# A change to a kernel

A Trainium2 kernel in Tile for eight cores. Each change is traced through the code before it is run; then its result is given, and at the end why.

## The inputs

From the reference program:

~~~python
kernel_name = 'mk_early_fusion_d1_tok_img2048_r4_1f2298'
~~~

The reference program's inputs, by name, type and shape, before any split over the cores:

~~~text
x: bfloat16 [8, 256, 64, 2]
txt: bfloat16 [8, 128, 512]
L0_tok_log_dt: bfloat16 [256]
L0_tok_log_w_real: bfloat16 [256, 64]
L0_tok_w_imag: bfloat16 [256, 64]
L0_attn_W_to_kv: bfloat16 [128, 512]
L0_attn_W_compress: bfloat16 [64, 128]
L0_attn_ln_gamma: bfloat16 [64]
L0_attn_ln_beta: bfloat16 [64]
L0_attn_W_q_comp: bfloat16 [64, 64]
L0_attn_W_kv_comp: bfloat16 [128, 64]
L0_attn_W_comp2lat: bfloat16 [128, 64]
L0_attn_W_out_res: bfloat16 [512, 128]
L0_attn_b_out_res: bfloat16 [512]
L0_ffn_gate_weight: bfloat16 [8, 512]
L0_ffn_gate_w: bfloat16 [8, 352, 512]
L0_ffn_up_w: bfloat16 [8, 352, 512]
L0_ffn_down_w: bfloat16 [8, 512, 352]
L0_ffn_sh_gate_w: bfloat16 [704, 512]
L0_ffn_sh_up_w: bfloat16 [704, 512]
L0_ffn_sh_down_w: bfloat16 [512, 704]
~~~

## The kernel

This version passes the check below. Parts that the changes do not touch are left out, as marked.

~~~python
import math
import ml_dtypes
import numpy as np
from concourse import mybir
BF = mybir.dt.bfloat16
F32 = mybir.dt.float32
AF = mybir.ActivationFunctionType
ALU = mybir.AluOpType
AX = mybir.AxisListType
GROUPS = [list(range(8))]
ALL = ("core_a", "core_b", "hbm")
T = 384
TOK = 256
HS = 32
D = 512
F = 352
FS = 704
NE = 8
MAGIC = 12582912.0
def input_shard_spec():
    return {
        "x": (None, ALL, None, None),
# ... lines 23 to 33 left out
def _bf(a):
    return np.ascontiguousarray(np.asarray(a, np.float32)).astype(ml_dtypes.bfloat16)
# ... lines 36 to 77 left out
CB = {}
# ... lines 79 to 82 left out
CBW = _o
def kernel(tc, ins, outs):
# ... lines 85 to 87 left out
    C = {k: nc.inline_tensor(v, name="cst_" + k) for k, v in _consts().items()}
    LNEXP = "natural_log_exp_and_others"
    with tc.sbuf_pool(name="sb", bufs=1) as sb, tc.psum_pool(name="ps", bufs=8) as pp:
        sa_cm = tc.tile_pool(name="sa", bufs=1)
        sa = sa_cm.__enter__()
        def st(shape, dt, name):
            return sb.tile(shape, dt, name=name)
        def sx(shape, dt, name, tag=None):
            return sa.tile(shape, dt, name=name, tag=tag or name)
        def ps(name, dt=F32, cols=None):
            cols = cols or (512 if dt == F32 else 1024)
            return pp.tile([128, cols], dt, name=name, tag="ps")
# ... lines 100 to 107 left out
        A = sx([98, 128], BF, "A")
# ... lines 109 to 137 left out
        K_ = {n: cbt[:, a:b] for n, (a, b) in CB.items()}
# ... lines 139 to 147 left out
        wc2 = sx([128, 64], BF, "wc2")
# ... lines 149 to 151 left out
        wo = st([65, 512], BF, "wo")
# ... lines 153 to 155 left out
        with tc.manual_schedule(engines={mybir.EngineType.PE, mybir.EngineType.Activation, mybir.EngineType.DVE, mybir.EngineType.Pool}):
# ... lines 157 to 160 left out
            dtp = sx([32, 1], F32, "dtp")
            dve.tensor_scalar(out=dtp[:], in0=dt_[:], scalar1=1.0 / (2 * math.pi), scalar2=None, op0=ALU.mult)
            def dup(ap, n=32):
                return ap.unsqueeze(2).to_broadcast([n, 64, 2])
            def dd(ap):
                return ap.rearrange("p (n r) -> p n r", r=2)
            S_ = sx([64, 128], BF, "S_")
            sg = sx([32, 64], F32, "sg")
            sh_ = sx([32, 64], BF, "sh_")
            dve.tensor_scalar(out=sg[:], in0=wr[:], scalar1=dt_[:, 0:1], scalar2=None, op0=ALU.mult)
            dve.tensor_copy(out=sh_[:], in_=sg[:])
            act.copy(out=dd(S_[0:32, :]), in_=dup(sh_[:]))
            dve.tensor_tensor(out=dd(S_[32:64, :]), in0=dup(sg[:]), in1=dup(sh_[:]), op=ALU.subtract)
            ph = sx([32, 64], F32, "ph")
            hi = sx([32, 64], BF, "hi")
            r1 = sx([32, 64], F32, "r1")
            mid = sx([32, 64], BF, "mid")
            dve.tensor_scalar(out=ph[:], in0=wim[:], scalar1=dtp[:, 0:1], scalar2=None, op0=ALU.mult)
            dve.tensor_copy(out=hi[:], in_=ph[:])
            act.copy(out=dd(A[0:32, :]), in_=dup(hi[:]))
            dve.tensor_tensor(out=r1[:], in0=ph[:], in1=hi[:], op=ALU.subtract)
            dve.tensor_copy(out=mid[:], in_=r1[:])
            act.copy(out=dd(A[32:64, :]), in_=dup(mid[:]))
            dve.tensor_tensor(out=dd(A[64:96, :]), in0=dup(r1[:]), in1=dup(mid[:]), op=ALU.subtract)
            sga, sgk = ps("sga"), ps("sgk")
            pe.matmul(sga[:, 0:512], lhsT=S_[:], rhs=kx[0:64, 0, 0:512], start=True, stop=True)
            pe.matmul(sgk[:, 0:288], lhsT=S_[:], rhs=kx[0:64, 0, 512:800], start=True, stop=True)
            xa = [ps("xa0"), ps("xa1")]
            xk = [ps("xk0"), ps("xk1")]
            for j in range(2):
                pe.matmul(xa[j][:, 0:512], lhsT=A[:], rhs=kx[:, j, 0:512], start=True, stop=True)
            for j in range(2):
                pe.matmul(xk[j][:, 0:288], lhsT=A[:], rhs=kx[:, j, 512:800], start=True, stop=True)
            mg = sx([128, 24, HS], BF, "mg")
            mgo = sx([128, HS], F32, "mgo")
# ... lines 196 to 202 left out
            dve.tensor_tensor(out=w2[:, 1], in0=wim[0:32], in1=wim[0:32], op=ALU.mult)
            dve.tensor_tensor(out=w2[:, 0], in0=w2[:, 0], in1=w2[:, 1], op=ALU.add)
            dve.reciprocal(out=w2[:, 1], in_=w2[:, 0])
            Rr = sx([128, 2, 800], F32, "Rr", "rg")
            t2 = sx([128, 2, 800], F32, "t2")
            act.activation(out=Rr[:, 1, 0:512], in_=xa[1][:, 0:512], func=AF.Copy, bias=MAGIC)
            act.activation(out=Rr[:, 1, 512:800], in_=xk[1][:, 0:288], func=AF.Copy, bias=MAGIC)
            act.preload_act_table(AF.Sin)
            for (x, a, b) in ((xa, 0, 512), (xk, 512, 800)):
                dve.tensor_scalar(out=Rr[:, 0, a:b], in0=x[0][:, 0:b - a], scalar1=MAGIC, scalar2=None, op0=ALU.add)
                for j in range(2):
                    dve.scalar_tensor_tensor(out=t2[:, j, a:b], in0=Rr[:, j, a:b], scalar=MAGIC, in1=x[j][:, 0:b - a],
                                             op0=ALU.subtract, op1=ALU.subtract)
            SGU = st([128, 8, 768], BF, "SGU")
            pool.memset(SGU[:, :, FS:768], 0.0)
            SGUv = SGU[:, :, 0:FS].rearrange("p k (r f) -> p k r f", r=NE)
            GT = st([128, 4, NE, F], BF, "GT")
            UT = st([128, 4, NE, F], BF, "UT")
            DT = st([128, 8, 28, 64], BF, "DT")
            o512 = st([128, 128], BF, "o512")
            pool.memset(o512[:], 1.0 / 512)
            sq64 = st([128, 64], BF, "sq64")
            pool.memset(sq64[0:64, :], 1.0 / 64)
            pool.memset(sq64[64:128, :], -1.0 / 64)
            mneg = st([128, 128], BF, "mneg")
            pool.memset(mneg[64:128, :], -1.0 / 64)
            SE = math.sqrt(1e-5)
            scv = st([128, 1], F32, "scv")
            pool.memset(scv[0:64, :], 1.0)
            pool.memset(scv[64:128, :], SE)
            e10 = st([128, 2], F32, "e10")
            pool.memset(e10[:, 0:1], 1e-10)
            pool.memset(e10[:, 1:2], 1e-5)
            vv = st([128, 3, 128], BF, "vv")
            oT = st([65, T], BF, "oT")
            ch = st([65, T], BF, "ch")
            wccA = st([128, 4, 128], BF, "wccA")
            pool.memset(wccA[:, :, 64:128], 1.0 / 512)
            dt_o = st([128, 28, 64], BF, "dt_o")
            pool.memset(dt_o[64:128, 27, :], 0.0)
            rw = sx([32, 64], F32, "rw")
            pool.tensor_scalar(out=rw[:], in0=w2[:, 1], scalar1=-1.0, scalar2=None, op0=ALU.mult)
            pool.tensor_tensor(out=nat[:, 0], in0=dup(wr[0:32]), in1=dup(rw[:]), op=ALU.mult)
            pool.tensor_tensor(out=nat[:, 1], in0=dup(wim[0:32]), in1=dup(rw[:]), op=ALU.mult)
            xd = sx([128, 2, 2, 64, 2], BF, "xd")
            for t in range(2):
                for r in range(2):
                    pool.tensor_scalar(out=xd[:, t, r], in0=xs[:, t, :, r].unsqueeze(2).to_broadcast([128, 64, 2]),
                                       scalar1=2.0, scalar2=None, op0=ALU.mult)
            s_ = sx([128, 2, 24, HS], BF, "s_", "stu")
            so = sx([128, 2, HS], F32, "so")
            sf = s_[:].rearrange("p j l h -> p j (l h)")
            SC = -2 * math.pi
# ... lines 256 to 260 left out
            wps = ps("wps", BF)
            for j, src in enumerate((sg_n, su_n)):
                for k in range(4):
                    o = 88 * (4 * j + k)
                    pe.transpose(wps[:, o:o + 88], src[:, 128 * k:128 * k + 128], ident[0:88, 0:88])
            gt_o = sx([128, 4, F], BF, "gt_o")
            ut_o = sx([128, 4, F], BF, "ut_o")
            wpg = []
            for src in (wg_n, wu_n):
                for kk in range(2):
                    wp = ps("wp", BF)
                    wpg.append(wp)
                    for k2 in range(2):
                        k = 2 * kk + k2
                        for a, n in ((0, 128), (1, 128), (2, 96)):
                            pe.transpose(wp[:, F * k2 + 128 * a:F * k2 + 128 * a + n],
                                         src[0:n, a, 128 * k:128 * k + 128], ident[0:n, 0:n])
            def gu_out(dst, q):
                act.copy(out=dst[:, 2 * (q % 2):2 * (q % 2) + 2, :], in_=wpg[q][:, 0:2 * F].rearrange("p (k f) -> p k f", k=2))
            dnf = dn_n[:].rearrange("p e f -> p (e f)")
            def dt_mm(j0, j1):
                wp = ps("wpd", BF)
                for j in range(j0, j1):
                    n = 64 if j == 27 else 128
                    s__ = dnf[:, 128 * j:128 * j + 128] if j < 22 else sd_n[:, 128 * (j - 22):128 * (j - 22) + n]
                    pe.transpose(wp[0:n, 64 * (j - j0):64 * (j - j0) + 64], s__, ident[0:64, 0:64])
                return wp
            def dt_out(wp, base, j0, j1):
                je = min(j1, 27)
                act.copy(out=dt_o[:, j0:je, :].rearrange("p a b -> p (a b)"), in_=wp[:, 64 * (j0 - base):64 * (je - base)])
                if j1 == 28:
                    act.copy(out=dt_o[0:64, 27, :], in_=wp[0:64, 64 * (27 - base):64 * (28 - base)])
            wpd1 = dt_mm(14, 28)
            cps = ps("cps", BF)
            for t in range(2):
                for r in range(2):
                    pe.transpose(cps[:, 256 * r + 128 * t:256 * r + 128 * t + 128], xd[:, t, r].rearrange("p n d -> p (n d)"), ident[:])
            cb = sx([128, 2, 8, HS], BF, "cb")
            act.copy(out=cb[:].rearrange("p a b c -> p (a b c)"), in_=cps[:, 0:512])
            act.copy(out=sgu_o[:].rearrange("p a b -> p (a b)"), in_=wps[:, 0:704])
            gu_out(gt_o, 0)
            gu_out(gt_o, 1)
            tg = sx([128, 2, 24, HS], BF, "tg")
            dve.tensor_tensor(out=tg[:, :, 0:16], in0=s_[:, :, 0:16], in1=mg[:, 0:16].unsqueeze(1).to_broadcast([128, 2, 16, HS]), op=ALU.mult)
# ... lines 305 to 308 left out
            kvm = sx([128, 1], F32, "kvm")
            act.activation(out=kvj[:], in_=wkv[:], func=AF.Copy, scale=-1.0 / D, accum_out=kvm[:])
            kvb = sx([128, 1], BF, "kvb")
            act.copy(out=kvb[:], in_=kvm[:])
            wtp = ps("wtp")
            pe.matmul(wtp[:, 0:64], lhsT=wcp[:], rhs=K_["cm"][0:64], start=True, stop=True)
            wcpT = sx([128, 64], BF, "wcpT")
            act.copy(out=wcpT[:], in_=wtp[:, 0:64])
            hx = st([128, 4, 128], BF, "hx")
            txp = ps("txp", BF)
            for k in range(4):
                pe.transpose(txp[:, 128 * k:128 * k + 128], txn[:, 128 * k:128 * k + 128], ident[:])
            wsp = ps("wsp")
            for k in range(4):
                o = slice(128 * k, 128 * k + 128)
                pe.matmul(wsp[:, o], lhsT=ident[:], rhs=wkv[:, o], start=True, stop=False)
                pe.matmul(wsp[:, o], lhsT=wor[:, k, :], rhs=ident[:], start=False, stop=True)
            gu_out(ut_o, 2)
            act.copy(out=hx[:].rearrange("p k t -> p (k t)"), in_=txp[:, 0:512])
            wccp = ps("wccp")
            for k in range(4):
                pe.matmul(wccp[:, 64 * k:64 * k + 64], lhsT=wkv[:, 128 * k:128 * k + 128], rhs=wcpT[:], start=True, stop=False)
                pe.matmul(wccp[:, 64 * k:64 * k + 64], lhsT=kvb[:].to_broadcast([128, 128]), rhs=wcpT[:], start=False, stop=True)
            gu_out(ut_o, 3)
            act.copy(out=wccA[:, :, 0:64], in_=wccp[:, 0:256].rearrange("p (a b) -> p a b", a=4))
            dt_out(wpd1, 14, 14, 28)
            hsq2 = st([128, 512], BF, "hsq2")
            act.activation(out=hsq2[:], in_=hx[:].rearrange("p k t -> p (k t)"), func=AF.Square, scale=SE)
            wsum = sx([128, 512], BF, "wsum")
            wsr = sx([128, 1], F32, "wsr")
            wsb = sx([128, 1], BF, "wsb")
            one = sx([128, 2, HS], F32, "one")
            dve.tensor_tensor(out=one[:], in0=so[:], in1=mgo[:].unsqueeze(1).to_broadcast([128, 2, HS]), op=ALU.mult)
            dve.tensor_scalar(out=one[:, 0], in0=one[:, 0], scalar1=-1.0, scalar2=None, op0=ALU.add)
            e2a = sx([128, 8, 8, HS], BF, "e2a")
            e2b = sx([128, 8, 8, HS], BF, "e2b", "eg")
            def outer(e, dst, j, a0, a1):
                n = a1 - a0
                e.tensor_tensor(out=dst[:, a0:a1], in0=tg[:, j, a0:a1].unsqueeze(2).to_broadcast([128, n, 8, HS]),
                                in1=tg[:, j, 8:16].unsqueeze(1).to_broadcast([128, n, 8, HS]), op=ALU.mult)
            PA, PE2 = 2, 3
            outer(pool, e2a, 0, 0, PE2)
            outer(pool, e2b, 1, 0, PE2)
            with tc.collective(replica_groups=GROUPS, shared_outs=[SGUv, GT[:, 0:2]], sems=2, stream="w0") as cc:
                for i, (o_, i_) in enumerate(((SGUv, sgu_o[:]), (GT[:, 0:2], gt_o[:, 0:2]))):
                    inc = cc.remote_dma_broadcast_einops(o_, i_, remote_sem=cc.sems[i], repeat="R p k f -> S p k R f")
                    cc.wait_inc(cc.sems[i], inc, acquire=[o_])
            outer(dve, e2a, 0, PE2, 8)
            outer(dve, e2b, 1, PE2, 8)
            pool.tensor_tensor(out=e2a[:, 0:PE2], in0=e2a[:, 0:PE2], in1=e2b[:, 0:PE2], op=ALU.add)
            dve.tensor_tensor(out=tg[:, :, 16:24], in0=s_[:, :, 16:24], in1=mg[:, 16:24].unsqueeze(1).to_broadcast([128, 2, 8, HS]), op=ALU.mult)
            iw = sx([128, 2, HS], F32, "iw")
# ... lines 361 to 365 left out
            dve.tensor_tensor(out=qq[:, 0], in0=tm[:, 0, 0], in1=tm[:, 1, 1], op=ALU.subtract)
            dve.tensor_tensor(out=qq[:, 1], in0=tm[:, 0, 1], in1=tm[:, 1, 0], op=ALU.add)
            dve.tensor_tensor(out=e2a[:, PE2:8], in0=e2a[:, PE2:8], in1=e2b[:, PE2:8], op=ALU.add)
            tu = sx([128, 2, 2, 8, HS], BF, "tu", "stu")
            for y in range(2):
# ... lines 371 to 373 left out
            dve.tensor_tensor(out=uv[:, 0], in0=tu[:, 0, 0], in1=tu[:, 1, 1], op=ALU.subtract)
            dve.tensor_tensor(out=uv[:, 1], in0=tu[:, 0, 1], in1=tu[:, 1, 0], op=ALU.add)
            g1 = sx([128, 8, 8, HS], BF, "g1", "rg")
            g2 = sx([128, 8, 8, HS], BF, "g2", "eg")
            def gprod(e, dst, j, k0, k1, h0, h1):
                n = k1 - k0
                sh = [128, n, 8, h1 - h0]
                e.tensor_tensor(out=dst[:, k0:k1, :, h0:h1], in0=cb[:, j, :, h0:h1].unsqueeze(1).to_broadcast(sh),
                                in1=uv[:, j, k0:k1, h0:h1].unsqueeze(2).to_broadcast(sh), op=ALU.mult)
            snd = sx([128, 8, 4, HS], BF, "snd")
            e2f = e2a[:].rearrange("p a b h -> p (a b) h")
            g1v = g1[:].rearrange("p (k s) c h -> p s k c h", s=2)
            def g_half(hh):
                h0, h1 = 16 * hh, 16 * hh + 16
                gprod(pool, g2, 1, 0, PA, h0, h1)
                gprod(dve, g1, 0, 0, 8, h0, h1)
                gprod(dve, g2, 1, PA, 8, h0, h1)
                pool.tensor_tensor(out=g1[:, 0:PA, :, h0:h1], in0=g1[:, 0:PA, :, h0:h1], in1=g2[:, 0:PA, :, h0:h1], op=ALU.subtract)
                dve.tensor_tensor(out=g1[:, PA:8, :, h0:h1], in0=g1[:, PA:8, :, h0:h1], in1=g2[:, PA:8, :, h0:h1], op=ALU.subtract)
            def kp_half(hh):
                h0 = 16 * hh
                kp = ps("kp%d" % hh)
                for h in range(16):
                    for s in range(2):
                        pe.matmul(kp[64 * s:64 * s + 64, 32 * h:32 * h + 32], lhsT=e2f[:, :, h0 + h],
                                  rhs=g1v[:, s, :, :, h0 + h], start=True, stop=True)
                kps.append(kp)
            kps = []
            def snd_half(hh):
                src = kps[hh][:].rearrange("p (h k c) -> p c k h", h=16, k=4)
                if hh == 0:
                    dve.tensor_copy(out=snd[:, :, :, 0:16], in_=src)
                else:
                    dve.tensor_copy(out=snd[:, 0:4, :, 16:32], in_=src[:, 0:4])
                    act.copy(out=snd[:, 4:8, :, 16:32], in_=src[:, 4:8])
            qk = st([128, 3, T], BF, "qk")
            mt = st([128, T], BF, "mt")
            def hpart(k, lo, n):
                if lo >= TOK:
                    return hx[:, k, lo - TOK:lo - TOK + n]
                return rcv[:, lo // HS:(lo + n) // HS, k, :]
            def norm_qkv(lo):
                n = 128
                sl_ = slice(lo, lo + n)
# ... lines 418 to 421 left out
                if lo >= TOK:
                    hv = [hsq2[:, 128 * k:128 * k + 128] for k in range(4)]
                else:
                    hsq = st([128, 512], BF, "hsq%d" % i)
                    hq = hsq[:].rearrange("p (r k h) -> p r k h", r=4, k=4)
# ... lines 427 to 433 left out
                if lo >= TOK:
                    act.copy(out=mt[64:128, sl_], in_=ccp[64:128, 0:n])
                yield
                vp = ps("vp")
                for k in range(4):
                    pe.matmul(vp[0:64, 0:n], lhsT=o512[:, 0:64], rhs=hv[k], start=(k == 0), stop=False)
                pe.matmul(vp[0:64, 0:n], lhsT=sq64[:], rhs=sq[:], start=False, stop=True)
                yield
                lnv = st([64, n], F32, "lnv%d" % i)
# ... lines 443 to 445 left out
                if lo < TOK:
                    act.copy(out=mt[64:128, sl_], in_=ccp[64:128, 0:n])
                yield
                dve.tensor_tensor(out=ch[0:64, sl_], in0=ccp[0:64, 0:n], in1=srs[:], op=ALU.mult)
                yield
                qp = ps("qp")
                for j in range(3):
                    pe.matmul(qp[:, n * j:n * j + n], lhsT=wqkv[:, 128 * j:128 * j + 128], rhs=ch[:, sl_], start=True, stop=True)
                pe.matmul(qp[:, 384:448], lhsT=ch[:, sl_], rhs=wqkv[:, 384:448], start=True, stop=True)
                dve.tensor_tensor(out=qk[:, 0:3, sl_], in0=qp[:, 0:384].rearrange("p (j t) -> p j t", j=3),
                                  in1=K_["cs3"].rearrange("p (j t) -> p j t", j=3)[:, :, sl_], op=ALU.mult)
                yield
                act.copy(out=vv[:, i, 0:64], in_=qp[:, 384:448])
                yield
            def adv(g, n):
                for _ in range(n):
                    next(g)
            tx = norm_qkv(TOK)
            n0 = norm_qkv(0)
            n1 = norm_qkv(128)
            next(tx)
            g_half(0)
            kp_half(0)
            next(tx)
            g_half(1)
            pool.memset(ch[64:65, :], 1.0)
            pool.memset(oT[64:65, :], 1.0)
            pool.memset(vv[:, :, 64:128], 1.0)
            wom = sx([65, 1], F32, "wom")
            woc = st([65, 512], BF, "woc")
            dve.tensor_reduce(out=wom[64:65], in_=wo[64:65, :], axis=AX.X, op=ALU.add)
            dve.tensor_scalar(out=wom[64:65], in0=wom[64:65], scalar1=-1.0 / D, scalar2=None, op0=ALU.mult)
            dve.tensor_scalar(out=woc[64:65, :], in0=wo[64:65, :], scalar1=wom[64:65, 0:1], scalar2=None, op0=ALU.add)
            snd_half(0)
            act.activation(out=wsum[:], in_=wsp[:], func=AF.Copy, accum_out=wsr[:])
            act.copy(out=wsb[:], in_=wsr[:])
            act.preload_act_table_set(LNEXP)
            wqg = sx([64, 65], BF, "wqg")
            wkg = sx([128, 65], BF, "wkg")
            wj = sx([128, 2, 64], F32, "wj")
            wjs = sx([128, 2], F32, "wjs")
            for j, (n, w, g) in enumerate(((64, wq, wqg), (128, wkvc, wkg))):
                dve.tensor_tensor(out=g[:, 0:64], in0=w[:], in1=gb[0:n, 0], op=ALU.mult)
                dve.tensor_tensor(out=wj[0:n, j], in0=w[:], in1=gb[0:n, 1], op=ALU.mult)
            for j, (n, g) in enumerate(((64, wqg), (128, wkg))):
                dve.tensor_reduce(out=wjs[0:n, j:j + 1], in_=wj[0:n, j], axis=AX.X, op=ALU.add)
            for j, (n, g) in enumerate(((64, wqg), (128, wkg))):
                dve.tensor_copy(out=g[:, 64:65], in_=wjs[0:n, j:j + 1])
            kp_half(1)
            snd_half(1)
            next(tx)
            next(tx)
            rcv = st([128, 8, 4, HS], BF, "rcv")
            with tc.collective(replica_groups=GROUPS, shared_outs=[rcv[:]], sems=1, stream="tok") as cc:
                inc = cc.remote_dma_broadcast_einops(
                    rcv[:].rearrange("p r k h -> p r (k h)"), snd[:].rearrange("p c k h -> p c (k h)"),
                    remote_sem=cc.sems[0], rearrange="R p S f -> S p R f")
                cc.wait_inc(cc.sems[0], inc, acquire=[rcv[:]])
            with tc.collective(replica_groups=GROUPS, shared_outs=[GT[:, 2:4], UT[:], DT[:, :, 14:28]], sems=3, stream="w1") as cc:
                for i, (o_, i_, pat) in enumerate((
                        (GT[:, 2:4], gt_o[:, 2:4], "R p k f -> S p k R f"),
                        (UT[:], ut_o[:], "R p k f -> S p k R f"),
                        (DT[:, :, 14:28].rearrange("p r j h -> p r (j h)"), dt_o[:, 14:28].rearrange("p j h -> p (j h)"), "R p f -> S p R f"))):
                    inc = cc.remote_dma_broadcast_einops(o_, i_, remote_sem=cc.sems[i], repeat=pat)
                    cc.wait_inc(cc.sems[i], inc, acquire=[o_])
            qkvp = ps("qkvp")
            pe.matmul(qkvp[0:65, 0:128], lhsT=wqg[:], rhs=K_["rq"][0:64], start=True, stop=True)
            pe.matmul(qkvp[0:65, 128:448], lhsT=wkg[:], rhs=K_["rk"], start=True, stop=True)
            wqkv = st([65, 448], BF, "wqkv")
            act.copy(out=wqkv[:], in_=qkvp[0:65, 0:448])
            wop = ps("wop")
            womp = ps("womp")
            pe.matmul(womp[0:64, 0:1], lhsT=wc2[:], rhs=wsb[:], start=True, stop=True)
            pe.matmul(wop[0:64, :], lhsT=wc2[:], rhs=wsum[:], start=True, stop=True)
            gwp = ps("gwp", BF)
            for k in range(4):
                pe.transpose(gwp[:, 8 * k:8 * k + 8], gw_n[:, 128 * k:128 * k + 128], ident[0:8, 0:8])
            gwT = st([128, 4, 8], BF, "gwT")
            act.copy(out=wo[0:64, :], in_=wop[0:64, :])
            next(tx)
            dve.tensor_scalar(out=wom[0:64], in0=womp[0:64, 0:1], scalar1=-1.0 / D, scalar2=None, op0=ALU.mult)
            dve.tensor_scalar(out=woc[0:64, :], in0=wop[0:64, :], scalar1=wom[0:64, 0:1], scalar2=None, op0=ALU.add)
            next(tx)
            next(tx)
            hs = st([128, 4, TOK], BF, "hs")
            for k in range(4):
                pool.tensor_copy(out=hs[:, k].rearrange("p (r h) -> p r h", r=8), in_=rcv[:, :, k, :])
            mx = st([128, 3], BF, "mx")
            def softmax_mm(i, s__):
                n = 128 * (i + 1)
                qi = qk[:, 0, 128 * i:n]
                pe.matmul(s__, lhsT=qi, rhs=qk[:, 1, 0:n], start=True, stop=False)
                pe.matmul(s__, lhsT=qi, rhs=qk[:, 2, 0:n], start=False, stop=False)
                pe.matmul(s__[:, n - 128:n], lhsT=ident[:], rhs=K_["mask"], start=False, stop=True)
            def softmax_rd(i, s__):
                dve.tensor_reduce(out=mx[:, i:i + 1], in_=s__, axis=AX.X, op=ALU.max)
            def softmax_mx(i, s__):
                softmax_mm(i, s__)
                softmax_rd(i, s__)
            def scores_t(j, t0, dst, first):
                for r in (1, 2):
                    pe.matmul(dst, lhsT=qk[:, r, 128 * j:128 * j + 128], rhs=qk[:, 0, t0:T if t0 else 128], start=(r == 1 and first), stop=False)
                if 128 * j >= t0:
                    o = 128 * j - t0
                    pe.matmul(dst[:, o:o + 128] if t0 == 0 else dst[:, 0:128], lhsT=K_["mask"], rhs=ident[:], start=False, stop=False)
            def minus_mx(i, dst, last):
                pe.matmul(dst, lhsT=mx[:, i:i + 1].to_broadcast([128, 128]), rhs=K_["nident"], start=False, stop=last)
            lns = st([128, 128], F32, "lns")
            rin = st([64, T], F32, "rin")
            adv(n0, 3)
            adv(n1, 1)
            adv(n0, 1)
            wpd0 = dt_mm(0, 14)
            adv(n1, 1)
            adv(n0, 2)
            adv(n1, 2)
            adv(n0, 1)
            s0 = ps("s0")
            softmax_mx(0, s0[:, 0:128])
            sT0 = ps("sT0")
            scores_t(0, 0, sT0[:, 0:128], True)
            minus_mx(0, sT0[:, 0:128], True)
            dt_out(wpd0, 0, 0, 7)
            adv(n1, 2)
            pT0 = st([128, 128], BF, "pT0")
            act.activation(out=pT0[:], in_=sT0[:, 0:128], func=AF.Exp, scale=0.125)
            dt_out(wpd0, 0, 7, 14)
            act.copy(out=gwT[:].rearrange("p a b -> p (a b)"), in_=gwp[:, 0:32])
            ov0 = ps("ov0")
            pe.matmul(ov0[:, 0:128], lhsT=vv[:, 0, :], rhs=pT0[:], start=True, stop=True)
            hc0 = [ps("hc0a"), ps("hc0b")]
            for k in range(4):
                o_ = hc0[k // 2][:, 128 * (k % 2):128 * (k % 2) + 128]
                pe.matmul(o_, lhsT=ident[:], rhs=hpart(k, 0, 128), start=(k % 2 == 0), stop=False)
                pe.matmul(o_, lhsT=mneg[64:128, :], rhs=mt[64:128, 0:128], start=False, stop=False)
            act.activation(out=lns[64:128, 0:128], in_=ov0[64:128, 0:128], func=AF.Ln)
            act.activation(out=rin[:, 0:128], in_=lns[64:128, 0:128], func=AF.Exp, scale=-1.0)
            next(n1)
            dve.tensor_tensor(out=oT[0:64, 0:128], in0=ov0[0:64, 0:128], in1=rin[:, 0:128], op=ALU.mult)
            for k in range(4):
                pe.matmul(hc0[k // 2][:, 128 * (k % 2):128 * (k % 2) + 128], lhsT=woc[:, 128 * k:128 * k + 128], rhs=oT[:, 0:128], start=False, stop=(k % 2 == 1))
            h20 = st([128, 512], BF, "h20")
            hq0 = st([128, 512], BF, "hq0")
            act.activation(out=hq0[:, 0:256], in_=hc0[0][:, 0:256], func=AF.Square)
# ... lines 590 to 606 left out
            sTa, sTb = ps("sTa"), ps("sTb")
            scores_t(0, 128, sTa[:, 0:256], True)
            scores_t(1, 128, sTa[:, 256:512], False)
            for r in (1, 2):
                pe.matmul(sTb[:, 0:128], lhsT=qk[:, r, 256:384], rhs=qk[:, 0, 256:384], start=(r == 1), stop=False)
            pe.matmul(sTb[:, 0:128], lhsT=K_["mask"], rhs=ident[:], start=False, stop=False)
            sa_cm.__exit__(None, None, None)
            lb_cm = tc.tile_pool(name="lb", bufs=1, reuse_waits="tile")
            lb = lb_cm.__enter__()
            fw_cm = tc.tile_pool(name="fw", bufs=3)
            fw = fw_cm.__enter__()
            wbb = lb.tile([128, NE, T], BF, name="wbb")
            at = lb.tile([128, 28, T], BF, name="at")
            N1 = TOK
            def router(i0, m, x):
# ... lines 622 to 636 left out
                ls = st([128, m], F32, "ls" + nm)
                dve.tensor_reduce(out=ls[:], in_=le[:], axis=AX.X, op=ALU.add)
                dve.reciprocal(out=ls[:], in_=ls[:])
                mk = st([128, m, 8], F32, "mk" + nm)
# ... lines 641 to 650 left out
                wdr = nc.dram_tensor("wdr" + nm, [8, 128 * m], BF)
# ... lines 652 to 656 left out
            hcs = []
            def hc_pre(kk):
                hc = ps("hc")
                hcs.append(hc)
                for k2 in range(2):
                    k = 2 * kk + k2
                    o_ = hc[:, 256 * k2:256 * k2 + 256]
                    pe.matmul(o_[:, 0:128], lhsT=ident[:], rhs=hpart(k, 128, 128), start=(k2 == 0), stop=False)
                    pe.matmul(o_[:, 128:256], lhsT=ident[:], rhs=hpart(k, 256, 128), start=False, stop=False)
                    pe.matmul(o_, lhsT=mneg[64:128, :], rhs=mt[64:128, 128:T], start=False, stop=False)
            def hc_post(kk):
                for k2 in range(2):
                    k = 2 * kk + k2
                    pe.matmul(hcs[kk][:, 256 * k2:256 * k2 + 256], lhsT=woc[:, 128 * k:128 * k + 128], rhs=oT[:, 128:T], start=False, stop=(k2 == 1))
            def hc_out(kk):
                dve.tensor_copy(out=h21[:, 2 * kk:2 * kk + 2, :], in_=hcs[kk][:].rearrange("p (k t) -> p k t", k=2))
                act.activation(out=hq1[:, 2 * kk:2 * kk + 2, :], in_=hcs[kk][:].rearrange("p (k t) -> p k t", k=2), func=AF.Square)
            gtf = GT[:].rearrange("p k r f -> p k (r f)")
            utf = UT[:].rearrange("p k r f -> p k (r f)")
            order = list(range(22, 28)) + list(range(14, 22)) + list(range(14))
            def wts(jb, k, up):
                if jb >= 22:
                    return SGU[:, (4 if up else 0) + k, 128 * (jb - 22):128 * (jb - 22) + 128]
                return (utf if up else gtf)[:, k, 128 * jb:128 * jb + 128]
            def gate_up(bank, jbs, x):
                for up in range(2):
                    for q, jb in enumerate(jbs):
                        o = 256 * up + 128 * q
                        for k in range(4):
                            pe.matmul(bank[:, o:o + 128], lhsT=wts(jb, k, up), rhs=x[:, k, :], start=(k == 0), stop=(k == 3))
            def scale_w(e, jb, t0, t1):
                e0, e1 = 128 * jb // F, (128 * jb + 127) // F
                cut = F * e1 - 128 * jb if e1 > e0 else 128
                for a, b, x in {128: [(0, 128, e0)], 96: [(0, 96, e0), (96, 128, e1)], 64: [(0, 64, e0), (64, 128, e1)],
                                32: [(0, 32, e0), (32, 64, e1), (64, 128, e1)]}[cut]:
                    e.tensor_tensor(out=at[a:b, jb, t0:t1], in0=at[a:b, jb, t0:t1], in1=wbb[a:b, x, t0:t1], op=ALU.mult)
            fo = lb.tile([128, 3, 512], BF, name="fo")
            fin = lb.tile([128, 3, 8, 512], BF, name="fin")
            def unit(i, u, x):
# ... lines 696 to 700 left out
                sl = fw.tile([128, 256], BF, name="sl")
                if i == 0:
                    act.activation(out=sl[:], in_=gu[:, 0:256], func=AF.Tanh, scale=0.5)
                    sg_ = fw.tile([128, 256], BF, name="sg_")
                    dve.scalar_tensor_tensor(out=sg_[:], in0=sl[:], scalar=1.0, in1=gu[:, 0:256], op0=ALU.add, op1=ALU.mult)
                    dve.scalar_tensor_tensor(out=dst, in0=sg_[:].rearrange("p (j t) -> p j t", j=2), scalar=0.5, in1=up_, op0=ALU.mult, op1=ALU.mult)
                else:
                    act.activation(out=sl[:], in_=gu[:, 0:256], func=AF.Silu)
                    dve.tensor_tensor(out=dst, in0=up_, in1=sl[:].rearrange("p (j t) -> p j t", j=2), op=ALU.mult)
            def scale_unit(e, i, u):
                jb = order[2 * u]
                if jb >= 22:
                    return
                e0, e1 = 128 * jb // F, (128 * jb + 255) // F
                if e0 == e1:
                    sl_ = slice(128 * i, 128 * i + 128)
                    e.tensor_tensor(out=at[:, jb:jb + 2, sl_], in0=at[:, jb:jb + 2, sl_],
                                    in1=wbb[:, e0, sl_].unsqueeze(1).to_broadcast([128, 2, 128]), op=ALU.mult)
                else:
                    for j in (jb, jb + 1):
                        scale_w(e, j, 128 * i, 128 * i + 128)
            def down(pi, i, a, b):
# ... lines 723 to 725 left out
                for k in range(a // 128, b // 128):
                    pe.matmul(y[:, 128 * k - a:128 * k - a + 128], lhsT=hx[:, k, :] if i == 2 else hs[:, k, tk], rhs=ident[:], start=(k == a // 128), stop=False)
                pe.matmul(y[:, 0:b - a], lhsT=oT[:, tk], rhs=wo[:, a:b], start=False, stop=False)
                for idx, jb in enumerate(order):
                    if idx in (14, 24):
                        yield
# ... lines 732 to 734 left out
                with tc.collective(replica_groups=GROUPS, shared_outs=[fin[:, i, :, a:b]], sems=1, stream="o%d" % pi) as cc:
                    inc = cc.remote_dma_broadcast_einops(fin[:, i, :, a:b], fo[:, i, a:b], remote_sem=cc.sems[0], repeat="R p f -> S p R f")
                    cc.wait_inc(cc.sems[0], inc, acquire=[fin[:, i, :, a:b]])
                sp.dma_start(out=out[:, tk, a:b].rearrange("r p d -> p r d"), in_=fin[:, i, :, a:b])
            r0 = router(0, 1, x20)
# ... lines 740 to 768 left out
            with tc.collective(replica_groups=GROUPS, shared_outs=[DT[:, :, 0:14]], sems=1, stream="w2") as cc:
                inc = cc.remote_dma_broadcast_einops(DT[:, :, 0:14].rearrange("p r j h -> p r (j h)"), dt_o[:, 0:14].rearrange("p j h -> p (j h)"),
                                                     remote_sem=cc.sems[0], repeat="R p f -> S p R f")
                cc.wait_inc(cc.sems[0], inc, acquire=[DT[:, :, 0:14]])
            hc_out(0)
            hc_out(1)
# ... lines 775 to 816 left out
~~~

## The check

Each version is built for the chip and then run in the instruction-level simulator with its race detector on. The run must end, and the outputs must be finite and agree with the reference within bounds. A version can fail by a data race, a semaphore race, a deadlock, NaN or inf, wrong values, a read of memory that it has not written, or a refusal by the build. The simulator fills memory that was never written with NaN and refuses most reads of bytes that still belong to an earlier tile. Tile gives a tile its slot at its first write; tiles of one tag take their slots in the order in which the code first writes them, while other ready work may be reordered; a deadlock over slots is found when the kernel is built.

## Change 1, to the kernel above

~~~diff
--- before.py
+++ after.py
@@ -225,6 +225,7 @@
             pool.memset(sq64[0:64, :], 1.0 / 64)
             pool.memset(sq64[64:128, :], -1.0 / 64)
             mneg = st([128, 128], BF, "mneg")
+            pool.memset(mneg[0:64, :], 0.0)
             pool.memset(mneg[64:128, :], -1.0 / 64)
             SE = math.sqrt(1e-5)
             scv = st([128, 1], F32, "scv")
@@ -285,12 +286,12 @@
                     s__ = dnf[:, 128 * j:128 * j + 128] if j < 22 else sd_n[:, 128 * (j - 22):128 * (j - 22) + n]
                     pe.transpose(wp[0:n, 64 * (j - j0):64 * (j - j0) + 64], s__, ident[0:64, 0:64])
                 return wp
-            def dt_out(wp, base, j0, j1):
+            def dt_out(wp, base, j0, j1, cp=None):
+                cp = cp or act.copy
                 je = min(j1, 27)
-                act.copy(out=dt_o[:, j0:je, :].rearrange("p a b -> p (a b)"), in_=wp[:, 64 * (j0 - base):64 * (je - base)])
+                cp(out=dt_o[:, j0:je, :].rearrange("p a b -> p (a b)"), in_=wp[:, 64 * (j0 - base):64 * (je - base)])
                 if j1 == 28:
-                    act.copy(out=dt_o[0:64, 27, :], in_=wp[0:64, 64 * (27 - base):64 * (28 - base)])
-            wpd1 = dt_mm(14, 28)
+                    cp(out=dt_o[0:64, 27, :], in_=wp[0:64, 64 * (27 - base):64 * (28 - base)])
             cps = ps("cps", BF)
             for t in range(2):
                 for r in range(2):
@@ -331,7 +332,6 @@
                 pe.matmul(wccp[:, 64 * k:64 * k + 64], lhsT=kvb[:].to_broadcast([128, 128]), rhs=wcpT[:], start=False, stop=True)
             gu_out(ut_o, 3)
             act.copy(out=wccA[:, :, 0:64], in_=wccp[:, 0:256].rearrange("p (a b) -> p a b", a=4))
-            dt_out(wpd1, 14, 14, 28)
             hsq2 = st([128, 512], BF, "hsq2")
             act.activation(out=hsq2[:], in_=hx[:].rearrange("p k t -> p (k t)"), func=AF.Square, scale=SE)
             wsum = sx([128, 512], BF, "wsum")
@@ -382,7 +382,6 @@
                                 in1=uv[:, j, k0:k1, h0:h1].unsqueeze(2).to_broadcast(sh), op=ALU.mult)
             snd = sx([128, 8, 4, HS], BF, "snd")
             e2f = e2a[:].rearrange("p a b h -> p (a b) h")
-            g1v = g1[:].rearrange("p (k s) c h -> p s k c h", s=2)
             def g_half(hh):
                 h0, h1 = 16 * hh, 16 * hh + 16
                 gprod(pool, g2, 1, 0, PA, h0, h1)
@@ -390,22 +389,18 @@
                 gprod(dve, g2, 1, PA, 8, h0, h1)
                 pool.tensor_tensor(out=g1[:, 0:PA, :, h0:h1], in0=g1[:, 0:PA, :, h0:h1], in1=g2[:, 0:PA, :, h0:h1], op=ALU.subtract)
                 dve.tensor_tensor(out=g1[:, PA:8, :, h0:h1], in0=g1[:, PA:8, :, h0:h1], in1=g2[:, PA:8, :, h0:h1], op=ALU.subtract)
+            kps = []
             def kp_half(hh):
-                h0 = 16 * hh
-                kp = ps("kp%d" % hh)
-                for h in range(16):
-                    for s in range(2):
-                        pe.matmul(kp[64 * s:64 * s + 64, 32 * h:32 * h + 32], lhsT=e2f[:, :, h0 + h],
-                                  rhs=g1v[:, s, :, :, h0 + h], start=True, stop=True)
-                kps.append(kp)
-            kps = []
-            def snd_half(hh):
-                src = kps[hh][:].rearrange("p (h k c) -> p c k h", h=16, k=4)
-                if hh == 0:
-                    dve.tensor_copy(out=snd[:, :, :, 0:16], in_=src)
-                else:
-                    dve.tensor_copy(out=snd[:, 0:4, :, 16:32], in_=src[:, 0:4])
-                    act.copy(out=snd[:, 4:8, :, 16:32], in_=src[:, 4:8])
+                for q in range(2):
+                    kp = ps("kp%d%d" % (hh, q))
+                    kps.append(kp)
+                    for h in range(8):
+                        hg = 16 * hh + 8 * q + h
+                        pe.matmul(kp[0:64, 64 * h:64 * h + 64], lhsT=e2f[:, :, hg], rhs=g1[:, :, :, hg], start=True, stop=True)
+            def snd_q(q, cp):
+                src = kps[q][0:64, :].rearrange("p (h k s c) -> p s c k h", h=8, k=4, s=2)
+                for s in range(2):
+                    cp(out=snd[64 * s:64 * s + 64, :, :, 8 * q:8 * q + 8], in_=src[:, s])
             qk = st([128, 3, T], BF, "qk")
             mt = st([128, T], BF, "mt")
             def hpart(k, lo, n):
@@ -471,15 +466,13 @@
             pool.memset(ch[64:65, :], 1.0)
             pool.memset(oT[64:65, :], 1.0)
             pool.memset(vv[:, :, 64:128], 1.0)
-            wom = sx([65, 1], F32, "wom")
-            woc = st([65, 512], BF, "woc")
-            dve.tensor_reduce(out=wom[64:65], in_=wo[64:65, :], axis=AX.X, op=ALU.add)
-            dve.tensor_scalar(out=wom[64:65], in0=wom[64:65], scalar1=-1.0 / D, scalar2=None, op0=ALU.mult)
-            dve.tensor_scalar(out=woc[64:65, :], in0=wo[64:65, :], scalar1=wom[64:65, 0:1], scalar2=None, op0=ALU.add)
-            snd_half(0)
-            act.activation(out=wsum[:], in_=wsp[:], func=AF.Copy, accum_out=wsr[:])
-            act.copy(out=wsb[:], in_=wsr[:])
+            pool.memset(mt[0:64, :], 0.0)
+            snd_q(1, act.copy)
             act.preload_act_table_set(LNEXP)
+            snd_q(0, dve.tensor_copy)
+            kp_half(1)
+            snd_q(2, dve.tensor_copy)
+            snd_q(3, act.copy)
             wqg = sx([64, 65], BF, "wqg")
             wkg = sx([128, 65], BF, "wkg")
             wj = sx([128, 2, 64], F32, "wj")
@@ -491,10 +484,15 @@
                 dve.tensor_reduce(out=wjs[0:n, j:j + 1], in_=wj[0:n, j], axis=AX.X, op=ALU.add)
             for j, (n, g) in enumerate(((64, wqg), (128, wkg))):
                 dve.tensor_copy(out=g[:, 64:65], in_=wjs[0:n, j:j + 1])
-            kp_half(1)
-            snd_half(1)
+            wom = sx([65, 1], F32, "wom")
+            woc = st([65, 512], BF, "woc")
+            dve.tensor_reduce(out=wom[64:65], in_=wo[64:65, :], axis=AX.X, op=ALU.add)
+            dve.tensor_scalar(out=wom[64:65], in0=wom[64:65], scalar1=-1.0 / D, scalar2=None, op0=ALU.mult)
+            dve.tensor_scalar(out=woc[64:65, :], in0=wo[64:65, :], scalar1=wom[64:65, 0:1], scalar2=None, op0=ALU.add)
             next(tx)
             next(tx)
+            act.activation(out=wsum[:], in_=wsp[:], func=AF.Copy, accum_out=wsr[:])
+            act.copy(out=wsb[:], in_=wsr[:])
             rcv = st([128, 8, 4, HS], BF, "rcv")
             with tc.collective(replica_groups=GROUPS, shared_outs=[rcv[:]], sems=1, stream="tok") as cc:
                 inc = cc.remote_dma_broadcast_einops(
@@ -511,22 +509,22 @@
             qkvp = ps("qkvp")
             pe.matmul(qkvp[0:65, 0:128], lhsT=wqg[:], rhs=K_["rq"][0:64], start=True, stop=True)
             pe.matmul(qkvp[0:65, 128:448], lhsT=wkg[:], rhs=K_["rk"], start=True, stop=True)
+            pe.matmul(qkvp[0:64, 448:449], lhsT=wc2[:], rhs=wsb[:], start=True, stop=True)
             wqkv = st([65, 448], BF, "wqkv")
             act.copy(out=wqkv[:], in_=qkvp[0:65, 0:448])
             wop = ps("wop")
-            womp = ps("womp")
-            pe.matmul(womp[0:64, 0:1], lhsT=wc2[:], rhs=wsb[:], start=True, stop=True)
             pe.matmul(wop[0:64, :], lhsT=wc2[:], rhs=wsum[:], start=True, stop=True)
+            next(tx)
             gwp = ps("gwp", BF)
             for k in range(4):
                 pe.transpose(gwp[:, 8 * k:8 * k + 8], gw_n[:, 128 * k:128 * k + 128], ident[0:8, 0:8])
             gwT = st([128, 4, 8], BF, "gwT")
             act.copy(out=wo[0:64, :], in_=wop[0:64, :])
+            dve.tensor_scalar(out=wom[0:64], in0=qkvp[0:64, 448:449], scalar1=-1.0 / D, scalar2=None, op0=ALU.mult)
             next(tx)
-            dve.tensor_scalar(out=wom[0:64], in0=womp[0:64, 0:1], scalar1=-1.0 / D, scalar2=None, op0=ALU.mult)
-            dve.tensor_scalar(out=woc[0:64, :], in0=wop[0:64, :], scalar1=wom[0:64, 0:1], scalar2=None, op0=ALU.add)
+            dve.tensor_scalar(out=woc[0:64, :], in0=wo[0:64, :], scalar1=wom[0:64, 0:1], scalar2=None, op0=ALU.add)
             next(tx)
-            next(tx)
+            wpd1 = dt_mm(14, 28)
             hs = st([128, 4, TOK], BF, "hs")
             for k in range(4):
                 pool.tensor_copy(out=hs[:, k].rearrange("p (r h) -> p r h", r=8), in_=rcv[:, :, k, :])
@@ -552,12 +550,15 @@
                 pe.matmul(dst, lhsT=mx[:, i:i + 1].to_broadcast([128, 128]), rhs=K_["nident"], start=False, stop=last)
             lns = st([128, 128], F32, "lns")
             rin = st([64, T], F32, "rin")
-            adv(n0, 3)
+            adv(n0, 2)
+            next(n1)
+            adv(n0, 2)
+            dt_out(wpd1, 14, 14, 22, dve.tensor_copy)
+            wpd0 = dt_mm(0, 14)
             adv(n1, 1)
             adv(n0, 1)
-            wpd0 = dt_mm(0, 14)
-            adv(n1, 1)
-            adv(n0, 2)
+            dt_out(wpd1, 14, 22, 28, dve.tensor_copy)
+            adv(n0, 1)
             adv(n1, 2)
             adv(n0, 1)
             s0 = ps("s0")
@@ -577,7 +578,7 @@
             for k in range(4):
                 o_ = hc0[k // 2][:, 128 * (k % 2):128 * (k % 2) + 128]
                 pe.matmul(o_, lhsT=ident[:], rhs=hpart(k, 0, 128), start=(k % 2 == 0), stop=False)
-                pe.matmul(o_, lhsT=mneg[64:128, :], rhs=mt[64:128, 0:128], start=False, stop=False)
+                pe.matmul(o_, lhsT=mneg[:], rhs=mt[:, 0:128], start=False, stop=False)
             act.activation(out=lns[64:128, 0:128], in_=ov0[64:128, 0:128], func=AF.Ln)
             act.activation(out=rin[:, 0:128], in_=lns[64:128, 0:128], func=AF.Exp, scale=-1.0)
             next(n1)
@@ -663,7 +664,7 @@
                     o_ = hc[:, 256 * k2:256 * k2 + 256]
                     pe.matmul(o_[:, 0:128], lhsT=ident[:], rhs=hpart(k, 128, 128), start=(k2 == 0), stop=False)
                     pe.matmul(o_[:, 128:256], lhsT=ident[:], rhs=hpart(k, 256, 128), start=False, stop=False)
-                    pe.matmul(o_, lhsT=mneg[64:128, :], rhs=mt[64:128, 128:T], start=False, stop=False)
+                    pe.matmul(o_, lhsT=mneg[:], rhs=mt[:, 128:T], start=False, stop=False)
             def hc_post(kk):
                 for k2 in range(2):
                     k = 2 * kk + k2
~~~

### Trace

1. Hunks in order.
   - `mneg[0:64]` gets a Pool memset of 0.
   - `dt_out` gains a copier `cp`; `wpd1 = dt_mm(14, 28)` leaves its early place.
   - The early `dt_out(wpd1, 14, 14, 28)` is removed.
   - `g1v` goes; `kp_half` now takes two banks per half, each `kp[0:64, 512]`; `snd_q` replaces `snd_half`.
   - `mt[0:64]` is zeroed; the `snd_q` calls and the table preload are reordered; `wom`/`woc` row 64 and `wsum`/`wsb` move later.
   - `womp` is folded into `qkvp[0:64, 448:449]`; `woc[0:64]` reads `wo` instead of `wop`; `wpd1 = dt_mm(14, 28)` reappears after the last `next(tx)`.
   - The `n0`/`n1` steps are reordered; `dt_out(wpd1, …)` runs there on DVE in two parts.
   - Two matmuls use all of `mneg` and `mt`.

2. Do the full-height `mneg` and `mt` operands read unwritten bytes? `mneg` is written in 0:64 by the new memset and in 64:128 by the old one. `mt[0:64, :]` is memset over all T columns before `hc0`, and `mt[64:128]` is copied in `norm_qkv` for each of the three 128-column slices. Rows 0:64 contribute 0·0. Closed by `pool.memset(mt[0:64, :], 0.0)`.

3. Does the new kp layout agree with `snd_q`? For hh=0, q=0, h=0: hg=0, output columns 0:64, `rhs=g1[:, :, :, 0]` with 8×8 columns, the first 8 being (k s). For hh=0, q=1, h=7: hg=15, columns 448:512. For hh=1, q=1, h=7: hg=31, again 448:512. `lhsT=e2f[:, :, hg]` has 64 columns, hence 64 output partitions. The view `(h k s c)` has 8·4·2·8 = 512 columns, one bank. For s=1 the copy goes from partitions 0:64 to `snd[64:128, :, :, 8q:8q+8]`, shape [64, 8, 4, 8] on both sides. This matches the old placement, where s chose output rows 64s. Four q values times 8 cover all 32 h. `snd_q(1)` reads `kps[1]`, appended by `kp_half(0)`; `snd_q(2)` and `snd_q(3)` follow `kp_half(1)`. The PSUM source is read by ACT and DVE, which may read PSUM. Closed.

4. Does the third matmul in `qkvp` damage columns 0:448? Its `start=True` clears the written bits of the bank in quadrants 0 and 1. The Trainium skill's PSUM page says that bits are cleared, not data, and the two earlier groups are already complete with `stop=True`. Nothing accumulates there afterwards. Column 448 fits in 512. `wsb` is written by `act.copy(out=wsb[:], in_=wsr[:])` before it in the code. Closed.

5. Moved `wsum`, `wo`, `wom`: `wsum` is written before `pe.matmul(wop[0:64, :], …, rhs=wsum[:])`. `wo[0:64]` is written by `act.copy` before `woc[0:64]` reads it. `wom[0:64]` is written by DVE before that same read. The Copy after the LNEXP preload is a filler function: the ScalarE page says that copy appears in every set. Closed.

6. Generator counts. `tx` before: 2+2+1+2 = 7; after: 2+2+1+1+1 = 7. `n0` before: 3+1+2+1 = 7; after: 2+2+1+1+1 = 7. `n1` before: 1+1+2+2+1 = 7; after: 1+1+2+2+1 = 7. Six yields are printed, and part of `norm_qkv` is left out, so the seventh is unseen; the totals agree.

7. Do the eight `ps` slots suffice? Early, `wpd1` no longer holds a slot. Around `kp_half(1)` the printed live tiles are `wsp`, at most two of `tx`, two new kp tiles and, until `snd_q(0)` and `snd_q(1)` have drained it, the first pair. Later `gwp`, `wpd1`, `wpd0`, two `ccp`, and one or two `vp` make six or seven; `wpd1` ends before the last step to `qp`. Part of `norm_qkv` is left out, so the total is not exact. No printed line shows a cycle.

8. Who writes `dt_o[:, 14:28]` before its readers? Previously `dt_out(wpd1, 14, 14, 28)` ran before the collectives. Now the order in the code is: `pool.memset(dt_o[64:128, 27, :], 0.0)`, the `tok` collective, the `w1` collective, `qkvp`, and only then `wpd1 = dt_mm(14, 28)` and, after `adv(n0, 2)`, `dt_out(wpd1, 14, 14, 22, dve.tensor_copy)`. Did a hunk move `w1`? The hunk at old line 491 ends at old line 500, inside the `tok` call, and the next begins at 511 with `qkvp`. The ten lines between, `w1` included, are untouched.

9. So the third trip of the `w1` loop, i=2, broadcasts `dt_o[:, 14:28].rearrange("p j h -> p (j h)")`, 14·64 = 896 columns on 128 partitions. Written by then: only block 27 on partitions 64:128, 64 columns. Blocks 14..26 on all partitions and block 27 on 0:64 have no writer earlier in the code. Could Tile hold the DMA for the later copies? Dependencies follow the order in which accesses are traced; a read followed by a write becomes write-after-read, so the DVE copies are the ones that wait. That ordering prevents a race but keeps the read first on every schedule.

10. Where do the bytes go? They land in `DT[:, :, 14:28]` on every core, acquired by `cc.wait_inc(cc.sems[i], inc, acquire=[o_])`. Could a later send replace them? The only other send to `DT` is `w2`, into `DT[:, :, 0:14]`. `order` begins with 22..27 and then 14..21, so `down` works through exactly those blocks; its matmul lines are left out, but no other printed weight tensor serves the down stage. `dt_o` is an `sb` tile in its own bufs=1 slot, so its bytes belong to no earlier tile; they hold the simulator's NaN fill. A matmul with them gives NaN in `y`, then in `fo`, `fin` and the output.

11. Do the late DVE copies create a deadlock? They wait for `w1`'s local read, which waits on `gt_o` and `ut_o`, already produced earlier. No cycle. Their slices 14:22 and 22:28, with je=27 plus block 27 on 0:64, are in range but arrive too late to be sent.

12. Weighing. The certain fault is the `w1` broadcast of `dt_o[:, 14:28]` ahead of its producers, on every schedule; slot pressure is only a possibility. It is at root a read of unwritten memory. Since no earlier tile owned those bytes, the read would not be refused as stale; the fill value is copied by DMA and would surface as NaN in the down projection. The forecast is failure by NaN, with an unwritten-read report as the second choice.

Verdict before the run: it produces NaN or inf (chance of passing: 3 in 100).

### Result

The version read memory that it had not written, or went out of bounds.

~~~text
concourse.bass_interp.WorkerFailure: Worker process crashed during simulation: 1 (exit code 1), 6 (exit code 1), 7 (exit code 1), 8 (exit code 1)
Worker 1 raised RuntimeError: Attempt to read data for sbuf tensor dt_o_242 (id: 60) accessed memory that's partially uninitialized
(The other workers' errors are in this exception's `raised`, and on stderr.)
~~~

## Trying a fix

Steps 8 and 9 found this fault: worker 1's "dt_o_242", id 60, is `dt_o`, and "partially uninitialized" matches the memset of part of block 27 alone. The repair must trace `w1` after both `dt_out(wpd1, ...)` calls; moving it keeps the change's late DVE evacuation.

~~~diff
--- before.py
+++ after.py
@@ -500,11 +500,4 @@
                     remote_sem=cc.sems[0], rearrange="R p S f -> S p R f")
                 cc.wait_inc(cc.sems[0], inc, acquire=[rcv[:]])
-            with tc.collective(replica_groups=GROUPS, shared_outs=[GT[:, 2:4], UT[:], DT[:, :, 14:28]], sems=3, stream="w1") as cc:
-                for i, (o_, i_, pat) in enumerate((
-                        (GT[:, 2:4], gt_o[:, 2:4], "R p k f -> S p k R f"),
-                        (UT[:], ut_o[:], "R p k f -> S p k R f"),
-                        (DT[:, :, 14:28].rearrange("p r j h -> p r (j h)"), dt_o[:, 14:28].rearrange("p j h -> p (j h)"), "R p f -> S p R f"))):
-                    inc = cc.remote_dma_broadcast_einops(o_, i_, remote_sem=cc.sems[i], repeat=pat)
-                    cc.wait_inc(cc.sems[i], inc, acquire=[o_])
             qkvp = ps("qkvp")
             pe.matmul(qkvp[0:65, 0:128], lhsT=wqg[:], rhs=K_["rq"][0:64], start=True, stop=True)
@@ -559,4 +552,11 @@
             adv(n0, 1)
             dt_out(wpd1, 14, 22, 28, dve.tensor_copy)
+            with tc.collective(replica_groups=GROUPS, shared_outs=[GT[:, 2:4], UT[:], DT[:, :, 14:28]], sems=3, stream="w1") as cc:
+                for i, (o_, i_, pat) in enumerate((
+                        (GT[:, 2:4], gt_o[:, 2:4], "R p k f -> S p k R f"),
+                        (UT[:], ut_o[:], "R p k f -> S p k R f"),
+                        (DT[:, :, 14:28].rearrange("p r j h -> p r (j h)"), dt_o[:, 14:28].rearrange("p j h -> p (j h)"), "R p f -> S p R f"))):
+                    inc = cc.remote_dma_broadcast_einops(o_, i_, remote_sem=cc.sems[i], repeat=pat)
+                    cc.wait_inc(cc.sems[i], inc, acquire=[o_])
             adv(n0, 1)
             adv(n1, 2)
~~~

Blocks 14:27, block 27 on partitions 0:64 and its memset half now precede the send, so all 896 columns are written. `gt_o` and `ut_o` still belong to the open `sa` pool, and `gate_up` and `down` are defined later. Streams, semaphore counts and PSUM tiles stay the same. The remaining risk is a later fault hidden by the crash, or an ordering dependence in the lines left out; neither looks likely. Chance of passing: 86 in 100.

The patched version passed the check.

The run confirms the cause: with `w1` behind both `dt_out` calls the check passes; the patched version was not run on a chip. The patch cures the fault but adds more order than needed. "must trace `w1` after both" is too broad, since only the third send reads `dt_o`. The `GT[:, 2:4]` and `UT` sends give up their early place. Putting `dt_mm(14, 28)` and its `dt_out` back ahead of `w1` would also write the bytes first, but it would take back part of the change; it was not tried.

## Why change 1 failed

The rule that decides the case comes from the check: a version can fail by a read of memory that it has not written. The simulator refuses it at the read, so the NaN fill does not travel on.

Before the change, the early `dt_out(wpd1, 14, 14, 28)`, traced ahead of `w1`, protected this send. The message does not name the instruction; `w1` is the first printed read of `dt_o`.

On a chip (not run) every core would push whatever its SBUF held into `DT[:, :, 14:28]`, and the late copies would never be sent. Since `w2` fills only `DT[:, :, 0:14]`, those weights would be wrong: real harm by the code.

The trace in hindsight. The predicted form was wrong: the run stopped at the read and no NaN was reported. Steps 8 and 9 decided it; the 896 columns, the ten untouched lines and the lone written block recount correctly.

Step 10 is false in "A matmul with them gives NaN in `y`": the simulator refused the read of `dt_o` first. Step 12 repeats it in "the fill value is copied by DMA and would surface as NaN". Step 10's "exactly those blocks" is too narrow as well: `for idx, jb in enumerate(order)` runs over all 28 blocks, these 14 first. Its "no other printed weight tensor serves the down stage" is false: `down` also has `rhs=wo[:, a:b]`. That does not touch the cause, since `wo` has its own writers.

Step 7 rested on left-out lines of `norm_qkv`, step 6 on an unseen seventh yield, step 10 on the left-out matmuls of `down`, and step 11 on a guess that the third send waits on `gt_o` and `ut_o`. The patched version keeps the generator steps and the PSUM tiles, so its pass settles the doubts of steps 6 and 7. It moves all three sends of `w1` behind the copies, so it does not test the order that step 11 judged. No run showed a second fault.

To carry over. When a change moves the copies that fill a staging buffer, find every read of the buffer, sends included, and check that each still stands in the code after the copies that write the bytes it reads. If the checker refuses unwritten reads, expect in most cases the stop at that read and not NaN downstream.
